# Finer hand-off of the second graph layer's rows to the gathers: four leading blocks interleaved chunk by chunk over four PSUM banks, with nine store phases on four semaphores

A Trainium2 kernel in raw Bass, reviewed for correctness before it was run.

## The reference

~~~python
import numpy as np
import jax
import jax.numpy as jnp
def _softmax(x, axis=-1):
    return jax.nn.softmax(x, axis=axis)
def _gelu(x):
    return jax.nn.gelu(x, approximate=True)
def _silu(x):
    return jax.nn.silu(x)
def _sigmoid(x):
    return jax.nn.sigmoid(x)
def _layernorm(x, axis=-1, eps=1e-05):
    m = jnp.mean(x, axis=axis, keepdims=True)
    v = jnp.var(x, axis=axis, keepdims=True)
    return (x - m) / jnp.sqrt(v + eps)
def _scatter_add(tgt, idx, src, axis=0):
    return tgt.at[idx].add(src)
def _segment_sum(src, seg, n):
    return jax.ops.segment_sum(src, seg, n)
kernel_name = 'mk_gnn_ffn_d1_gnn_r8_190ec1'
def setup_inputs(seed: int=0):
    np.random.seed(seed)
    _w = jnp.asarray
    def _rec_inputs():
        import jax
        import jax.numpy as jnp
        _gk = jax.random.key(seed)
        x = -0.0002117 + 1 * jax.random.normal(jax.random.fold_in(_gk, 1), (12500, 256), jnp.float32)
        _s = jax.random.randint(jax.random.fold_in(_gk, 2), (100000,), 0, 12500, jnp.int32)
        _d = jax.random.randint(jax.random.fold_in(_gk, 3), (100000,), 0, 12500, jnp.int32)
        _loop = jnp.arange(12500, dtype=jnp.int32)
        src = jnp.concatenate([_s, _d, _loop])
        dst = jnp.concatenate([_d, _s, _loop])
        _o = jnp.argsort(dst, stable=True)
        src = src[_o]
        dst = dst[_o]
        edge_weight = jax.random.uniform(jax.random.fold_in(_gk, 12), (212500,), jnp.float32, 0.0, 1)
        return (x, src, dst, edge_weight)
    x, src, dst, edge_weight = _rec_inputs()
    def _L0_gnn_setup():
        import jax, jax.numpy as jnp
        import numpy as np
        N = 12500
        E = 400000
        F = 256
        EPS = 1e-05
        def _spmm_plus_eye(rows, cols, vals, X):
            msgs = vals[:, None] * X[cols]
            agg = jax.ops.segment_sum(msgs, rows, num_segments=N)
            return agg + X
        def _batchnorm_relu(x, gamma, beta):
            mean = jnp.mean(x, axis=0)
            var = jnp.mean(jnp.square(x - mean), axis=0)
            xn = (x - mean) * jax.lax.rsqrt(var + EPS)
            return jax.nn.relu(xn * gamma + beta)
        key = jax.random.key(seed)
        k1, k2, k3, k4, k5, k6 = jax.random.split(key, 6)
        stdv = 1.0 / np.sqrt(F)
        return {'feature': jax.random.normal(k1, (N, F), dtype=jnp.float32), 'rows': jax.random.randint(k2, (E,), 0, N, dtype=jnp.int32), 'cols': jax.random.randint(k3, (E,), 0, N, dtype=jnp.int32), 'vals': jax.random.uniform(k4, (E,), dtype=jnp.float32), 'W1': jax.random.uniform(k5, (F, F), jnp.float32, -stdv, stdv), 'W2': jax.random.uniform(k6, (F, F), jnp.float32, -stdv, stdv), 'gamma': jnp.ones((F,), jnp.float32), 'beta': jnp.zeros((F,), jnp.float32)}
    _L0_gnn_all = _L0_gnn_setup()
    _L0_gnn_in = {k: v for k, v in _L0_gnn_all.items() if k in ('W1', 'W2', 'gamma', 'beta')}
    del _L0_gnn_all
    def _L0_ffn_setup():
        import jax, jax.numpy as jnp
        import numpy as np
        NUM_EXPERTS = 8
        TOP_K = 2
        B, S, D = (8, 1024, 256)
        def _moe(tokens, router_w, w1, b1, w2, b2):
            N = tokens.shape[0]
            E = router_w.shape[0]
            logits = tokens.astype(jnp.float32) @ router_w.astype(jnp.float32).T
            probs = jax.nn.softmax(logits, axis=-1)
            rw, re = jax.lax.top_k(probs, TOP_K)
            if TOP_K > 1:
                rw = rw / jnp.maximum(rw.sum(-1, keepdims=True), 1e-12)
            rw = rw.astype(tokens.dtype)
            combine = jnp.zeros((N, E), tokens.dtype).at[jnp.arange(N)[:, None], re].set(rw)
            out = tokens
            for e in range(E):
                h = jax.nn.gelu(tokens @ w1[e] + b1[e], approximate=False)
                y = h @ w2[e] + b2[e]
                out = out + combine[:, e:e + 1] * y
            return out
        key = jax.random.key(seed)
        ks = jax.random.split(key, 4)
        scale = 1.0 / np.sqrt(D).astype(np.float32)
        return {'input_embeddings': jax.random.normal(ks[0], (B, S, D), jnp.float32), 'router_w': jax.random.normal(ks[1], (NUM_EXPERTS, D), jnp.float32) * scale, 'w1': jax.random.normal(ks[2], (NUM_EXPERTS, D, D), jnp.float32) * scale, 'b1': jnp.zeros((NUM_EXPERTS, D), jnp.float32), 'w2': jax.random.normal(ks[3], (NUM_EXPERTS, D, D), jnp.float32) * scale, 'b2': jnp.zeros((NUM_EXPERTS, D), jnp.float32)}
    _L0_ffn_all = _L0_ffn_setup()
    _L0_ffn_in = {k: v for k, v in _L0_ffn_all.items() if k in ('router_w', 'w1', 'b1', 'w2', 'b2')}
    del _L0_ffn_all
    return {'x': x, 'src': src, 'dst': dst, 'edge_weight': edge_weight, 'L0_gnn_W1': _L0_gnn_in['W1'], 'L0_gnn_W2': _L0_gnn_in['W2'], 'L0_gnn_gamma': _L0_gnn_in['gamma'], 'L0_gnn_beta': _L0_gnn_in['beta'], 'L0_ffn_router_w': _L0_ffn_in['router_w'], 'L0_ffn_w1': _L0_ffn_in['w1'], 'L0_ffn_b1': _L0_ffn_in['b1'], 'L0_ffn_w2': _L0_ffn_in['w2'], 'L0_ffn_b2': _L0_ffn_in['b2']}
def reference(x, src, dst, edge_weight, L0_gnn_W1, L0_gnn_W2, L0_gnn_gamma, L0_gnn_beta, L0_ffn_router_w, L0_ffn_w1, L0_ffn_b1, L0_ffn_w2, L0_ffn_b2):
    import jax
    import jax.numpy as jnp
    def _L0_gnn_ref(feature, rows, cols, vals, W1, W2, gamma, beta):
        import jax, jax.numpy as jnp
        import numpy as np
        N = 12500
        E = 400000
        F = 256
        EPS = 1e-05
        def _spmm_plus_eye(rows, cols, vals, X):
            msgs = vals[:, None] * X[cols]
            agg = jax.ops.segment_sum(msgs, rows, num_segments=N)
            return agg + X
        def _batchnorm_relu(x, gamma, beta):
            mean = jnp.mean(x, axis=0)
            var = jnp.mean(jnp.square(x - mean), axis=0)
            xn = (x - mean) * jax.lax.rsqrt(var + EPS)
            return jax.nn.relu(xn * gamma + beta)
        support = feature @ W1
        out = _spmm_plus_eye(rows, cols, vals, support)
        out = _batchnorm_relu(out, gamma, beta)
        out = _spmm_plus_eye(rows, cols, vals, out @ W2)
        return out
    def _L0_ffn_ref(input_embeddings, router_w, w1, b1, w2, b2):
        import jax, jax.numpy as jnp
        import numpy as np
        NUM_EXPERTS = 8
        TOP_K = 2
        B, S, D = (8, 1024, 256)
        def _moe(tokens, router_w, w1, b1, w2, b2):
            N = tokens.shape[0]
            E = router_w.shape[0]
            logits = tokens.astype(jnp.float32) @ router_w.astype(jnp.float32).T
            probs = jax.nn.softmax(logits, axis=-1)
            rw, re = jax.lax.top_k(probs, TOP_K)
            if TOP_K > 1:
                rw = rw / jnp.maximum(rw.sum(-1, keepdims=True), 1e-12)
            rw = rw.astype(tokens.dtype)
            combine = jnp.zeros((N, E), tokens.dtype).at[jnp.arange(N)[:, None], re].set(rw)
            out = tokens
            for e in range(E):
                h = jax.nn.gelu(tokens @ w1[e] + b1[e], approximate=False)
                y = h @ w2[e] + b2[e]
                out = out + combine[:, e:e + 1] * y
            return out
        b, s, d = input_embeddings.shape
        tokens = input_embeddings.reshape(b * s, d)
        return _moe(tokens, router_w, w1, b1, w2, b2).reshape(b, s, d)
    x = x + _L0_gnn_ref(_layernorm(x, axis=-1), src, dst, edge_weight, L0_gnn_W1, L0_gnn_W2, L0_gnn_gamma, L0_gnn_beta)
    x = x + _L0_ffn_ref(_layernorm(x, axis=-1)[None], L0_ffn_router_w, L0_ffn_w1, L0_ffn_b1, L0_ffn_w2, L0_ffn_b2)[0]
    return x
_drawn_inputs = setup_inputs
def setup_inputs(seed=0):
    import zlib
    import numpy as np
    out = dict(_drawn_inputs(seed))
    spreads = {'L0_gnn_gamma': (1.0, 0.2),
     'L0_gnn_beta': (0.0, 0.1),
     'L0_ffn_b1': (0.0, 0.675),
     'L0_ffn_b2': (0.0, 0.457)}
    factors = {}
    for name, (base, spread) in spreads.items():
        noise = np.random.default_rng([zlib.crc32(name.encode()), seed]).standard_normal(out[name].shape)
        drawn = base * np.exp(spread * noise) if base else spread * noise
        out[name] = jnp.asarray(drawn.astype(out[name].dtype))
    for name, factor in factors.items():
        out[name] = (out[name] * factor).astype(out[name].dtype)
    return out
~~~

## The kernel before

This version passed the check below.

Parts that the change does not touch are left out, as marked.

~~~python
import concourse.bass as bass
from concourse import mybir
from contextlib import ExitStack
F32 = mybir.dt.float32
FR = mybir.dt.float32r
BF16 = mybir.dt.bfloat16
I32 = mybir.dt.int32
U32 = mybir.dt.uint32
ALU = mybir.AluOpType
ACT = mybir.ActivationFunctionType
AX = mybir.AxisListType
N = 12500
F = 256
E = 212500
P = 128
R = 125
NB = N // R
PE_P = 125
EC = 1700
GC = 5
NG = EC // GC
GE = GC * PE_P
TG, PG = 4, 85
SG = 20
NSG = EC // SG
GS = SG // GC
KC = 17
WP = 4
KM = KC - 1
TB = 10
NT = NB // TB
NMF = NB * KM
NCF = NMF + NT
MAIN = KM * P
FROW = 1856
HI, LO = 13, 8
CG = 85
GB = 60
RW = F + 4
CH = (E + NB * 127) // 128
NCOL = 1760
XB = 10
NX = NB // XB
GE2, JC, JP = 1968, 16, 123
G2 = 108
TAIL = E - (G2 - 1) * GE2
NK = G2 // 2
BE = 2 * GE2
EIGHTH = GE2 // 8
PADN = 2048
STRIDE = KC * P
RMAX = PADN + (NB - 1) * STRIDE + KC * P
ZROW = RMAX + PADN + 8
NDUMP = 5
GFILL = 90
FILL0 = 10
MW = 16 * RW
VC = P + 4
WC = 96
XR = 4
SB = 4
SBS = [(b, SB) for b in range(0, NB - 2 * SB, SB)] + [(b, 2) for b in range(NB - 2 * SB, NB, 2)]
NS = len(SBS)
STARTS = {b: i for i, (b, n) in enumerate(SBS)}
ROWS = {3: 0, 7: 4, 11: 8, 14: 12, 18: 15, 21: 19, NS - 1: 22}
NEXP = 8
EPS = 1e-05
PR = 8
RL = 8
NBB = 3
NDG = 4
PC = 4
PIECES = [(b, k, PC) for b in range(NB) for k in range(0, KM, PC)]
NU = len(PIECES)
EARLY = [(34, 32), (62, 60), (92, 88)]
HPH = [n for _, n in EARLY] + [NB]
SEQ = [(b, k) for p in range(4) for b in range(2) for k in range(p * PC, (PC, 2 * PC, 3 * PC, KC)[p])]
SEQ += [(b, k) for b in range(2, NB) for k in range(KC)]
FIRST = [2 * PC * p for p in range(4)]
WAT = [36 + 4 * q for q in range(2 * WP)]
MAINS = [o for o, (b, k) in enumerate(SEQ) if k < KM]
LR, HR, SRD = 8, 3, 4
GR, GRL, SR, HR2 = 12, 20, 12, 9
IOW = 6
LEAD = 5
TPC = 6
class Own:
    def __init__(self, s):
        self.s, self.n = s, 0
    def done(self, i):
        i.then_inc(self.s, 1)
# ... lines 92 to 103 left out
def terms_free(e, u, r_mm):
    v = [x for x in range(u) if not whole(x)][-HR:]
    if len(v) == HR:
        e.wait_ge(r_mm, v[0] + 1)
def tabs_upto(u):
    return u + 1 + (u + 4 * TB - 1) // (4 * TB)
def tails_upto(b):
    return b + 1 + b // TB + 1
def place_of(c):
    return MAINS[c]
def main_of(o):
    o0 = o // (2 * KC) * 2
    return sum(k < KM for b, k in SEQ[o0 * KC:o]) + o0 * KM
def pairs_before(i):
    return sum(n // 2 for b, n in SBS[:i])
def l2_before(i, ex):
    return NEXP * pairs_before(i) + ex * (SBS[i][1] // 2)
def moe_order(chunks, first, up, down, end):
    flow = [iter(())]
    def tick():
        next(flow[0], None)
    for t in range(NS + 2):
        flow[0] = chunks(t) if t < NS else iter(())
        nxt = first(t - 1, tick) if 1 <= t <= NS else iter(())
        if t >= 2:
            i = t - 2
# ... lines 130 to 142 left out
def build(nc, x, src, dst, ew, W1, W2, gamma, beta, rw, w1, b1, w2, b2, out, force=None):
    h1 = nc.dram_tensor("h1", (N, F), F32, kind="Internal").ap()
    h2 = nc.dram_tensor("h2", (N, F), F32, kind="Internal").ap()
    tabd = nc.dram_tensor("tabd", (P * NCOL, 4), F32, kind="Internal").ap()
    tab_rows = tabd.rearrange("(p c) k -> p (c k)", p=P)
    msgd = nc.dram_tensor("msgd", (ZROW + 1, RW), F32, kind="Internal").ap()
    sbd = nc.dram_tensor("sbd", (1, G2 * GE2), BF16, kind="Internal").ap()
    loopd = [nc.dram_tensor(f"loopd{k}", (N, 1), F32, kind="Internal").ap() for k in range(2)]
    def msg_piece(b, k, n):
        r0 = PADN + b * STRIDE + k * P
        return msgd[r0:r0 + n * P, :].rearrange("(p k) r -> p (k r)", k=n)
    with ExitStack() as ctx:
        def sb(name, shape, dt=F32):
            return ctx.enter_context(nc.sbuf_tensor(name, shape, dt))
        def sem(name):
            return ctx.enter_context(nc.semaphore(name))
        ident = sb("ident", [P, P])
        iota_f = sb("iota_f", [P, P])
        iota_p = sb("iota_p", [P, 1])
        W1s = sb("W1s", [P, 2, F])
# ... lines 163 to 170 left out
        psum = [ctx.enter_context(nc.psum_tensor(f"ps{i}", [P, 512], F32)) for i in range(8)]
# ... lines 172 to 180 left out
        A = Cut(phase.enter_context(nc.sbuf_tensor("A", [P, 34620], F32)))
        def half(n, p=P):
            return A((n + 1) // 2, p).bitcast(BF16)
        SBRF = [half(max(2 * G2 * JC, BE)) for i in range(3)]
        SBR = [t[:, 0:BE] for t in SBRF]
        CUMF = half(BE)
        CUM = [CUMF[0:NB], half(BE, NB)]
        vals = half(G2 * 7 * JC, JP)
        corr = half(G2 * JC, JP)
        VV = [half(VC * JC, JP) for i in range(2)]
# ... lines 191 to 208 left out
        raw = Cut(inner.enter_context(nc.sbuf_tensor("raw", [P, 4 * GE2], F32)))
        rS, rD, rW, rB = (raw(GE2, G2) for i in range(4))
        inner.close()
        OHP = [phase.enter_context(nc.sbuf_tensor(f"OHP{i}", [JP, P * JC], BF16)) for i in range(2)]
        DT = [phase.enter_context(nc.sbuf_tensor(f"DT{i}", [P, 512], FR)) for i in range(8)]
        winH, winL = ([phase.enter_context(nc.sbuf_tensor(f"win{n}{i}", [P, F], FR)) for i in range(3)] for n in "HL")
        winR = [phase.enter_context(nc.sbuf_tensor(f"winR{i}", [P, F], F32)) for i in range(3)]
# ... lines 216 to 294 left out
        acc = phase.enter_context(nc.sbuf_tensor("acc", [P, NB * F], F32))
        XW = 19520
        X0 = inner.enter_context(nc.sbuf_tensor("X0", [P, XW], F32))
# ... lines 298 to 342 left out
        def sem_1(name):
            return one_way.enter_context(nc.semaphore(name))
# ... lines 345 to 357 left out
        def pool_begin(e):
            e.iota(iota_f[:, :].bitcast(I32), pattern=[[1, P]], base=0, channel_multiplier=0).then_inc(cst, 1)
            e.iota(iota_p[:, :].bitcast(I32), pattern=[[0, 1]], base=0, channel_multiplier=1).then_inc(cst, 1)
            e.memset(ident[:, :], 0.0).then_inc(cst, 1)
            e.memset(ones, 1.0).then_inc(cst, 1)
            e.wait_ge(cst, 4)
            e.affine_select(out=ident[:, :], in_=ident[:, :], compare_op=ALU.not_equal, fill=1.0,
                            base=0, pattern=[[-1, P]], channel_multiplier=1).then_inc(cst, 1)
            e.affine_select(out=lowT, in_=ones, compare_op=ALU.is_gt, fill=0.0,
                            base=0, pattern=[[1, P]], channel_multiplier=-1).then_inc(cst, 1)
            e.memset(zrow, 0.0).then_inc(cst, 1)
        def sp_begin(e):
# ... lines 370 to 375 left out
            def load_x(i):
                if i >= XR:
                    e.wait_ge(st_x[i % XR], 32 * (i // XR))
                both(e, lnx[i % XR], rows10(x, i), ld_x[i % XR])
            for i in range(XR):
                load_x(i)
            e.wait_ge(cst, 7)
            for r0 in (0, RMAX):
                e.dma_start(msgd[r0:r0 + PADN, :].rearrange("(p k) r -> p k r", p=P),
                            zrow[:, 0:RW].rearrange("p (o r) -> p o r", o=1).broadcast_to([P, PADN // P, RW])).then_inc(fillm, 16)
            e.dma_start(msgd[RMAX + PADN:ZROW + 1, :], zrow[0:ZROW + 1 - RMAX - PADN, 0:RW]).then_inc(fillm, 16)
            for k in range(2):
                e.dma_start(loopd[k].rearrange("(p n) o -> p (n o)", p=R), zrow[0:R, 0:NB]).then_inc(fillm, 16)
# ... lines 389 to 439 left out
        def dve_begin(e, own):
# ... lines 441 to 462 left out
            ready()
            e.scalar_tensor_tensor(rS, rB, -float(R), rS, ALU.mult, ALU.add).then_inc(edg, 1)
            e.wait_ge(edg, 1)
            for p in range(8):
# ... lines 467 to 481 left out
        def dve_constants(e, own):
# ... lines 483 to 518 left out
            for k in range(2):
                S = rhsS[k].rearrange("p (s v) -> p s v", v=WC)
# ... lines 521 to 566 left out
        def dve_norm(e, own, i):
            a = lnx[i % XR]
            e.wait_ge(ld_x[i % XR], 32 * (i // XR + 1))
            if i:
                e.wait_ge(ln_ab, i)
# ... lines 572 to 590 left out
        def h1_stored(e):
            for k in range(XR):
                e.wait_ge(st_x[k], 32 * len(range(k, NX, XR)))
        def dve_sums(e, own, k):
            B, C = SBR[k % 3][0:NB], CUM[k % 2]
# ... lines 596 to 606 left out
        def dve_counts(e, own, k):
            C = CUM[k % 2]
# ... lines 609 to 619 left out
        def dve_cells(e, own, k):
            B, C = SBR[k % 3][0:NB], CUM[k % 2]
            S = rhsS[k % 2].rearrange("p (s v) -> p s v", v=WC)
# ... lines 623 to 654 left out
        def dve_place(e, own, g):
            s_ = slice((g % 2) * JC, (g % 2 + 1) * JC)
            V = VV[g % 2].rearrange("p (h c l) -> p h c l", h=8, l=2)
# ... lines 658 to 678 left out
        def dve_record(e, own, g):
            q = psum[1][:, 0:VC]
            M = msg[g % 3].rearrange("p (t r k) -> p r t k", r=4, k=RW)
# ... lines 682 to 691 left out
            e.wait_ge(own.s, own.n)
            e.scalar_tensor_tensor(idxI[g % 4], idf[g][:, 0:4], float(RMAX), iota4, ALU.min, ALU.add).then_inc(recd, 1)
        def dve_rank(e, own, k):
            dve_sums(e, own, k)
# ... lines 696 to 727 left out
        def pe_select(e, k, s_):
            B, C = SBR[k % 3], CUM[k % 2]
            S = rhsS[k % 2].rearrange("p (s v) -> p s v", v=WC)
# ... lines 731 to 740 left out
        def pe_place(e, g):
            O = OHP[g % 2][:, :].rearrange("p (h q l) -> p h q l", q=P, l=2)
            V = VV[g % 2].rearrange("p (h c l) -> p h c l", h=8, l=2)
# ... lines 744 to 761 left out
        def pe_expand(e, g, t):
# ... lines 763 to 766 left out
            D = DT[u % 8]
# ... lines 768 to 809 left out
        def act_messages(e):
# ... lines 811 to 826 left out
            def scale(g, n0, n1):
                M = msg[g % 3].rearrange("p (t k) -> p t k", k=RW)
# ... lines 829 to 857 left out
        def pool_messages(e):
# ... lines 859 to 866 left out
            for k in range(3):
                e.memset(msg[k].rearrange("p (t k) -> p t k", k=RW)[:, :, F + 3], 0.0).then_inc(msgz, 1)
            split(0)
            split(1)
            for g in range(G2):
# ... lines 872 to 878 left out
                for t in range(4):
# ... lines 880 to 884 left out
                    e.indirect_dma_start(msgd, bass.IndirectOffsetOnAxis(ap=idxI[g % 4][:, t:t + 1], axis=0),
                                         msg[g % 3][:, t * 4 * RW:(t + 1) * 4 * RW], None).then_inc(scat[t], 16)
            e.wait_ge(vio, 2)
            for k in range(2):
                e.indirect_dma_start(loopd[k], bass.IndirectOffsetOnAxis(ap=loopI[:, k:k + 1], axis=0), loopD[:, k, :], None).then_inc(scat[k], 16)
        def sp_messages(e):
# ... lines 891 to 901 left out
            def fill(b):
                r0 = PADN + b * STRIDE + FROW
                e.dma_start(msgd[r0:r0 + STRIDE - FROW, :].rearrange("(p k) r -> p (k r)", k=4), zrow[0:(STRIDE - FROW) // 4]).then_inc(fillm, 16)
            e.wait_ge(r0c, 1)
            h1_stored(e)
# ... lines 907 to 965 left out
        def dve_verdict(e, own):
            def ready():
                e.wait_ge(own.s, own.n)
            def worst(col, of, limit, op=ALU.max, beyond=ALU.is_gt):
                own.done(e.tensor_reduce(vtmp, of, AX.X, op))
                ready()
# ... lines 972 to 987 left out
            ready()
            worst(4, tmpv[:, 0:G2 - 2], 4 * 129)
            worst(5, base[:, G2:G2 + 1], KC * P - 3)
            worst(6, base[:, G2:G2 + 1], FROW, ALU.min, ALU.is_lt)
            starts = r0z[0:1, :].rearrange("p (g k) -> p g k", k=2)[:, :, 0]
            own.done(e.tensor_tensor(tmpv[0:1, 0:G2 - 2], starts[:, 2:G2], starts[:, 0:G2 - 2], ALU.subtract))
            ready()
            own.done(e.tensor_reduce(vtmp[0:1, :], tmpv[0:1, 0:G2 - 2], AX.X, ALU.min))
            ready()
            own.done(e.tensor_scalar(viol[0:1, 11:12], vtmp[0:1, :], float(P), None, ALU.is_lt))
            ready()
            for i, (g, n) in enumerate(EARLY):
                worst(8 + i, base[:, g:g + 1], PIECES[i + 1][1] * P, ALU.min, ALU.is_lt)
                first = r0z[0:1, 0:2 * g].rearrange("p (g k) -> p g k", k=2)[:, :, 0]
                own.done(e.tensor_reduce(vtmp[0:1, :], first, AX.X, ALU.max))
                ready()
                own.done(e.scalar_tensor_tensor(viol[0:1, 11:12], vtmp[0:1, :], float(n * R - 64), viol[0:1, 11:12], ALU.is_gt, ALU.add))
                ready()
            own.done(e.tensor_reduce(vtmp, base[:, GFILL:GFILL + 1], AX.X, ALU.max))
            ready()
            e.tensor_scalar(viol[0:NB, 7:8], vtmp, float(FROW - 4), None, ALU.is_gt).then_inc(vio, 1)
            e.wait_ge(vsum, 2)
            own.done(e.tensor_reduce(flagf, psum[0][0:1, 0:12], AX.X, ALU.add))
# ... lines 1011 to 1022 left out
            e.wait_ge(evc, 16 * G2)
            e.tensor_scalar(flagI, flagf, 1.0, None, ALU.min).then_inc(flg, 1)
        def pe_verdict(e):
            e.wait_ge(vio, 1)
# ... lines 1027 to 1030 left out
            e.wait_ge(vio, 3)
            e.matmul(psum[0][0:1, 0:12], ones[:, 0:1], viol, start=True, stop=True).then_inc(vsum, 1)
            e.wait_ge(vio, 4)
            e.matmul(psum[0][:, 16:16 + NB + 1], ones[0:NB, :], tailL, start=True, stop=True).then_inc(vsum, 1)
            e.wait_ge(vio, 5)
            e.transpose(psum[0][0:R, 128:128 + NB], loopT[0], ident[0:NB, 0:NB]).then_inc(vsum, 1)
        def pe_dense1_y(e, i, aT):
            b0, n = SBS[i]
            for k in range(2):
                q = 2 + (4 * i + k) % 6
                if 4 * i + k >= 6:
                    o = 4 * i + k - 6
                    e.wait_ge(*((d1_cp, 2 * (o // 4) + o % 4 + 1) if o % 4 < 2 else (d1_y, 2 * (o // 4) + o % 4 - 1)))
                for j in range(n):
                    m = e.transpose(psum[q][:, j * R:(j + 1) * R], acc[0:R, (b0 + j) * F + k * P:(b0 + j) * F + (k + 1) * P], ident[0:R, 0:R])
                m.then_inc(d1_tr, 1)
            e.wait_ge(d1_cp, 2 * (i + 1))
            for m_ in range(2):
                q = 2 + (4 * i + 2 + m_) % 6
                o = 4 * i + 2 + m_ - 6
                if o >= 0:
                    e.wait_ge(*((d1_cp, 2 * (o // 4) + o % 4 + 1) if o % 4 < 2 else (d1_y, 2 * (o // 4) + o % 4 - 1)))
                for k in range(2):
                    m = e.matmul(psum[q][:, 0:n * R], W1s[:, k, m_ * P:(m_ + 1) * P], aT[:, k * 512:k * 512 + n * R],
# ... lines 1055 to 1072 left out
        def dve_bn(e, own):
            e.wait_ge(d1_bs, 2 * NS)
            for m_ in range(2):
                own.done(e.bn_aggr(bn[:, 20 + 2 * m_:22 + 2 * m_], bst[:, m_, :]))
# ... lines 1077 to 1088 left out
        def act_bn(e, aT):
            e.wait_ge(bnv, 1)
            e.activation(bn[:, 8:10], bn[:, 6:8], ACT.Sqrt).then_inc(bn_rt, 1)
            e.wait_ge(bnv, 2)
            e.wait_ge(d1_mm, 2 * NS)
            for i, (b0, n) in enumerate(SBS):
                if i >= 2:
# ... lines 1096 to 1099 left out
        def pe_bn(e, aT):
            e.wait_ge(d1_y, 2 * NS)
            for i, (b0, n) in enumerate(SBS):
                e.wait_ge(d1_h, 2 * (i + 1))
# ... lines 1104 to 1111 left out
                    m.then_inc(d1_bt, 1)
        def dve_rows(e):
            for i, (b0, n) in enumerate(SBS):
                e.wait_ge(d1_h, 2 * (i + 1))
                for h in range(0, n, 2):
                    w = pairs_before(i) + h // 2
                    e.wait_ge(d1_bt, w + 1)
                    e.tensor_copy(acc_b(b0 + h, 2), psum[w % 8][0:R, :]).then_inc(d1_hc, 1)
        def h2_stored(e, p):
            n0, n1 = HPH[p - 1] if p else 0, HPH[p]
            ends = [b + n for b, n in SBS]
            stores = sum(n0 < x <= n1 for x in ends) + sum(n0 < ends[i] <= n1 for i in ROWS)
            e.wait_ge(st_h[p], 32 * len(range(p, NX, XR)) + 16 * stores)
        def sp_rows(e):
            for i, (b0, n) in enumerate(SBS):
                to = st_h[sum(b0 >= x for x in HPH)]
                e.wait_ge(d1_hc, pairs_before(i) + n // 2)
                e.dma_start(rows3(h2, b0, n)[0:112], acc_b(b0, n).rearrange("p (b f) -> p b f", f=F)[0:112]).then_inc(to, 16)
                if i in ROWS:
                    a, m = SBS[ROWS[i]][0], b0 + n - SBS[ROWS[i]][0]
                    e.dma_start(rows3(h2, a, m)[112:R], acc_b(a, m).rearrange("p (b f) -> p b f", f=F)[112:R]).then_inc(to, 16)
        class Read:
            def __init__(self, stack):
                def st(name, n, dt=F32):
                    return stack.enter_context(nc.sbuf_tensor(name, [P, n], dt))
                aT0 = st("aT0", 1024)
                with ExitStack() as first:
                    self.L = [first.enter_context(nc.sbuf_tensor(f"L{i}", [P, PC * RW], F32)) for i in range(LR)]
                    self.tail = [first.enter_context(nc.sbuf_tensor(f"tail{i}", [P, RW], F32)) for i in range(2)]
# ... lines 1141 to 1150 left out
            def of(self, u):
                b, k, n = PIECES[u]
                L3 = self.L[u % LR].rearrange("p (k r) -> p k r", r=RW)[:, 0:n, :]
                H = self.mH[terms_slot(u)][:, 0:n * F].rearrange("p (k f) -> p k f", f=F)
                low = self.low[u % LR].rearrange("p (k r) -> p k r", r=RW)[:, 0:n, 0:F]
                return n, L3, H, low, self.S[u % SRD][:, 0:n * R].rearrange("p (k f) -> p k f", f=R)
        def selected(e, u):
            v = split_upto(u, whole)
            if whole(u):
                e.wait_ge(r_sela, u + 1 - v)
            else:
                e.wait_ge(r_sel, v)
        def acc_load(e, i):
            both(e, acc_b(i * XB, XB).rearrange("p (b f) -> p b f", f=F), rows3(h1, i * XB, XB), ld_a[i % 2])
        def sp_read(e, B):
            for u, (b, k, n) in enumerate(PIECES):
                if k == 2 * PC and b == 0:
                    acc_load(e, 0)
                if k == 0 and b % XB == XB // 2 and b + XB < NB:
                    acc_load(e, b // XB + 1)
                if u >= LR:
                    e.wait_ge(r_tab, tabs_upto(u - LR))
                    e.wait_ge(r_mm, u - LR + 1)
                e.dma_start(B.L[u % LR][:, 0:n * RW],
                            msg_piece(b, k, n)).then_inc(ldm[u % LR], 16)
        def act_read(e, B):
            def high(u):
                n, L3, H, Lo, S3 = B.of(u)
                e.wait_ge(ldm[u % LR], 16 * (u // LR + 1))
                if whole(u):
                    if u >= SRD:
                        e.wait_ge(r_mm, u - SRD + 1)
                    if u == 1:
                        e.wait_ge(r_sel, 1)
                    for k in range(n):
                        e.activation(S3[:, k, :], iota_f[:, 0:R], ACT.Square, bias=L3[:, k, F + 1:F + 2], scale=-1.0).then_inc(r_sq, 1)
                    e.wait_ge(r_sq, sum(PIECES[x][2] for x in range(u + 1) if whole(x)))
                    e.activation(S3, S3.bitcast(F32), ACT.Relu, bias=B.one, scale=-1.0).then_inc(r_sela, 1)
                    return
# ... lines 1190 to 1206 left out
        def pool_read(e, B):
# ... lines 1208 to 1215 left out
            for u, (b, k, n) in enumerate(PIECES):
                _, L3, H, Lo, S3 = B.of(u)
                if k == 0 and b % TB == 2 and 2 <= b // TB + 1 < NT:
                    fetch(b // TB + 1)
                e.wait_ge(ldm[u % LR], 16 * (u // LR + 1))
                if not whole(u):
                    e.wait_ge(r_hi, split_upto(u, whole))
                    terms_free(e, u, r_mm)
                    e.tensor_tensor(Lo[:, 0:1, :], L3[:, 0:1, 0:F], H[:, 0:1, :].bitcast(F32), ALU.subtract).then_inc(r_lop, 1)
                selected(e, u)
                e.tensor_copy(tab3[:, b * KM + k:b * KM + k + n, :], L3[:, :, F:F + 3]).then_inc(r_tab, 1)
                if k == PC and b % TB == 0:
                    j = b // TB
                    e.wait_ge(t_gat[j % 2], 16 * (G2 + 1 + j // 2 + 1))
                    e.tensor_copy(tab3[:, NMF + j, :], B.tail[j % 2][:, F:F + 3]).then_inc(r_tab, 1)
        def dve_read(e, B, own):
            own.done(e.tensor_copy(B.iota, iota_f[:, 0:R].rearrange("p (a b) -> p a b", b=5)))
            own.done(e.memset(B.one, 1.0))
            e.wait_ge(own.s, own.n)
            def parts(u):
                n, L3, H, Lo, S3 = B.of(u)
                if whole(u):
                    return
                e.wait_ge(ldm[u % LR], 16 * (u // LR + 1))
                if u >= SRD:
                    e.wait_ge(r_mm, u - SRD + 1)
# ... lines 1242 to 1247 left out
            def tail(j):
                T = B.tail[j % 2]
# ... lines 1250 to 1262 left out
            for u, (b, k, n) in enumerate(PIECES):
# ... lines 1264 to 1269 left out
                if k + n == KM:
                    e.wait_ge(r_mm, u + 1)
                    e.wait_ge(ld_a[b // XB % 2], 32 * (b // XB // 2 + 1))
                    e.scalar_tensor_tensor(acc_b(b), acc_b(b), own1[:, b:b + 1], psum[b % 2][0:R, 0:F], ALU.mult, ALU.add).then_inc(r_add, 1)
                if k == PC and b and b in STARTS:
                    dve_dense1_y(e, STARTS[b] - 1)
            dve_dense1_y(e, NS - 1)
        def pe_read(e, B):
            for u, (b, k0, n) in enumerate(PIECES):
                _, L3, H, Lo, S3 = B.of(u)
                q = b % 2
                selected(e, u)
                e.wait_ge(ldm[u % LR], 16 * (u // LR + 1))
                if k0 == 0 and b >= 2:
                    e.wait_ge(r_add, b - 1)
# ... lines 1285 to 1308 left out
        class Last:
            def __init__(self, stack):
                def split(name, n):
                    return stack.enter_context(nc.sbuf_tensor(name, [P, n], FR))
                cut = Cut(stack.enter_context(nc.sbuf_tensor("X1", [P, 8200], F32)))
# ... lines 1314 to 1325 left out
                gcut = Cut(stack.enter_context(nc.sbuf_tensor("G1", [P, (GRL - 2) * F], F32)))
                self.G = [gcut(F) for i in range(GRL - 2)] + [W1s[:, k, :] for k in range(2)]
                self.S2 = [split(f"s2{i}", R) for i in range(SR)]
                self.iota = stack.enter_context(nc.sbuf_tensor("iota6", [P, R // 5 * IOW], F32))
# ... lines 1330 to 1342 left out
        def pool_last(e, B):
            def tail(j):
                if j >= 2:
                    e.wait_ge(g_mm, TB * KC * (j - 1))
                e.indirect_dma_start(B.tailG[j % 2], None, h2, bass.IndirectOffsetOnAxis(ap=tab3[:, NMF + j, 0:1].bitcast(I32), axis=0)
                                     ).then_inc(t_gat[j % 2], 16)
            def gather(c):
                if c >= GRL:
                    if whole2(c - GRL):
                        e.wait_ge(g_mm, place_of(c - GRL) + 1)
                    else:
                        e.wait_ge(g_lo, split_upto(c - GRL, whole2))
                b, k = SEQ[place_of(c)]
                m = b * KM + k
                of = h2 if c >= FIRST[3] else h2[0:HPH[sum(c >= x for x in FIRST) - 1] * R, :]
                e.indirect_dma_start(B.G[c % GRL], None, of, bass.IndirectOffsetOnAxis(ap=tab3[:, m, 0:1].bitcast(I32), axis=0)
                                     ).then_inc(gatl[c % GRL], 16)
            for c in range(NMF):
                if c in FIRST:
                    h2_stored(e, FIRST.index(c))
                if c == FIRST[3] or c >= TB * KM and c % (TB * KM) == 4:
                    if c == FIRST[3]:
                        e.wait_ge(idxr, 2)
                    tail(c // (TB * KM))
                gather(c)
        def iota5(B):
            return B.iota[:, :].rearrange("p (a b) -> p a b", b=IOW)[:, :, 0:5]
        def dve_prepare(e, B, o):
            b, k = SEQ[o]
            c, m = main_of(o), b * KM + k
            if o >= SR:
                e.wait_ge(g_mm, o - SR + 1)
            e.tensor_scalar(B.S2[o % SR][:, :].rearrange("p (a b) -> p a b", b=5), iota5(B), tab3[:, m, 1:2] if k < KM else tailD[:, b:b + 1],
                            None, ALU.is_equal).then_inc(g_sel, 1)
            if k == KM:
# ... lines 1378 to 1388 left out
        def act_prepare(e, B, o):
            b, k = SEQ[o]
            c, m = main_of(o), b * KM + k
            if k == KM:
                j = b // TB
                if b % TB == 0:
                    e.wait_ge(t_gat[j % 2], 16 * (G2 + 1 + NT // 2 + j // 2 + 1))
                    if j >= 2:
                        e.wait_ge(g_mm, TB * KC * (j - 1))
                    e.activation(B.tailH[j % 2][:, :], B.tailG[j % 2], ACT.Identity, scale=tab3[:, NMF + j, 2:3]).then_inc(t_hi, 1)
                return
            e.wait_ge(gatl[c % GRL], landed(c))
            w_ = tab3[:, m, 2:3]
            if whole2(c):
                e.activation(B.G[c % GRL], B.G[c % GRL], ACT.Identity, scale=w_).then_inc(g_hi, 1)
                return
            if c >= HR2:
                e.wait_ge(g_mm, place_of(c - HR2) + 1)
            e.activation(B.gH[c % HR2][:, :], B.G[c % GRL], ACT.Identity, scale=w_).then_inc(g_hi, 1)
        def pe_chunk(e, B, o):
            b, k = SEQ[o]
            c = main_of(o)
            q = b % 2
            Sc = B.S2[o % SR][:, :]
            if k == 0 and b >= 2:
                e.wait_ge(g_add, b - 1)
            e.wait_ge(g_sel, o + 1)
            if k == KM:
                j = b // TB
                e.wait_ge(t_hi, NT + j + 1)
                e.matmul(psum[q][0:R, 0:F], Sc, B.tailH[j % 2][:, :], start=False, stop=False)
                e.wait_ge(t_sel, tails_upto(NB - 1) + j + 1)
                e.matmul(psum[q][0:R, 0:F], Sc, B.tailL[j % 2][:, :], start=False, stop=True).then_inc(g_mm, 1)
                return
            e.wait_ge(g_hi, c + 1)
            if whole2(c):
                m = e.matmul(psum[q][0:R, 0:F], Sc.bitcast(F32), B.G[c % GRL], start=k == 0, stop=False)
            else:
                e.matmul(psum[q][0:R, 0:F], Sc, B.gH[c % HR2][:, :], start=k == 0, stop=False)
                e.wait_ge(g_lo, split_upto(c, whole2))
                m = e.matmul(psum[q][0:R, 0:F], Sc, B.gL[c % HR2][:, :], start=False, stop=False)
            m.then_inc(g_mm, 1)
        def sp_last(e, B, zsrc):
            def rows(i, to, of, s_):
                b0, n = SBS[i]
                both(e, to[:, 0:n * F].rearrange("p (b f) -> p b f", f=F), rows3(of, b0, n), s_)
# ... lines 1435 to 1451 left out
            for k in range(4):
                e.wait_ge(st_o[k], 32 * len(range(k, NS, 4)))
        def pe_last(e, B, gathered):
            def chunks(t):
# ... lines 1456 to 1459 left out
            def first(i, tick):
                b0, n = SBS[i]
                Zs, C, TT = B.Z(i), B.comb[i % 2], B.tT
                if gathered:
                    e.wait_ge(g_add, b0 + n)
                else:
                    e.wait_ge(ld_z[i % 4], 32 * (i // 4 + 1))
# ... lines 1467 to 1515 left out
            def up(i, ex, tick):
                n = SBS[i][1]
                H, L = B.tH[i % 2], B.tL[i % 2]
# ... lines 1519 to 1535 left out
            def down(i, ex, tick):
                n = SBS[i][1]
                H, L = B.hH[ex % 2], B.hL[ex % 2]
# ... lines 1539 to 1634 left out
        def dve_last(e, B, own, gathered):
# ... lines 1636 to 1649 left out
            def chunks(t):
                b0, n = SBS[t]
                for o in range(b0 * KC, (b0 + n) * KC) if gathered else ():
                    b, k = SEQ[o]
                    if o + LEAD < NB * KC:
                        dve_prepare(e, B, o + LEAD)
                    if o in WAT:
                        weights(WAT.index(o))
                    if k == KC - 1:
                        a = B.Zb[t % 4][:, (b - b0) * F:(b - b0 + 1) * F]
                        e.wait_ge(ld_z[t % 4], 32 * (t // 4 + 1))
                        e.wait_ge(g_mm, o + 1)
                        e.scalar_tensor_tensor(a, a, own1[:, b:b + 1], psum[b % 2][0:R, 0:F], ALU.mult, ALU.add).then_inc(g_add, 1)
                    yield
            def first(i, tick):
                b0, n = SBS[i]
                Zs, X, C, rt = B.Z(i), B.xt, B.comb[i % 2], B.rt
                v = small[0:R, 570:598]
                tick()
                yield
                e.wait_ge(ld_xt, 32 * (i + 1))
                for h in range(0, n, 2):
# ... lines 1672 to 1707 left out
                L = bank(i, "lg")[0:R, 0:8 * n].rearrange("p (b e) -> p b e", e=8)
# ... lines 1709 to 1789 left out
        GSR, LAG = 6, 4
# ... lines 1791 to 1931 left out
        def dve_general_slots(e, own):
# ... lines 1933 to 1946 left out
            def slots(g):
# ... lines 1948 to 1964 left out
                if g >= 4:
                    e.wait_ge(gsc[r], 16 * GC * (g // 4))
                e.scalar_tensor_tensor(gposI[:, r * GC:(r + 1) * GC], Bb, float(NCOL), C, ALU.mult, ALU.add).then_inc(gslt, 1)
            e.wait_ge(base_, 1)
            e.wait_ge(recz, 1)
# ... lines 1970 to 2010 left out
        def pool_general_map(e):
            scattered_general(e)
            for k in range(2):
                if k:
                    e.wait_ge(gbm, 1)
                e.iota(ci, pattern=[[1, half]], base=k * half, channel_multiplier=0).then_inc(gio, 1)
        def pe_general_map(e):
            e.wait_ge(slr, NG)
# ... lines 2019 to 2024 left out
        def dve_general_map(e, own):
            e.wait_ge(rnk, NG)
            for k in range(2):
# ... lines 2028 to 2032 left out
                for h in range(2):
                    at = k * half + h * 440
                    e.tensor_scalar(bkI[0:1, at:at + 440], psum[1 + h][0:1, 0:440], -1.0, float(F), ALU.add, ALU.mult).then_inc(gbk, 1)
            e.wait_ge(gbk, 4)
            e.wait_ge(gtab, 16)
            e.tensor_copy(gtab3[:, :, 3].bitcast(I32), gtab3[:, :, 0]).then_inc(gti, 1)
            e.wait_ge(gti, 1)
        def pool_general_sum(e, a, hd):
            e.wait_ge(gti, 1)
            if a:
                for p in range(4):
                    h2_stored(e, p)
            for c in range(CH):
                if a or c >= GR:
                    o = a * CH + c - GR if c >= GR else CH
                    e.wait_ge(ga_mm, o + 1 if c >= GR else CH)
                e.indirect_dma_start(gG[c % GR], None, hd, bass.IndirectOffsetOnAxis(ap=gtab3[:, c, 3:4].bitcast(I32), axis=0)
                                     ).then_inc(gat[c % GR], 16)
        def pe_general_sum(e, a):
            for c in range(CH):
                o = a * CH + c
                e.wait_ge(gat[c % GR], 16 * (a * len(range(c % GR, CH, GR)) + c // GR + 1))
                e.wait_ge(ga_sel, o + 1)
                if c >= PR or a:
                    e.wait_ge(ga_add, o - PR + 1 if c >= PR else a * CH)
                e.matmul(psum[c % PR][0:R, 0:F], gS[c % GSR], gG[c % GR], start=True, stop=True).then_inc(ga_mm, 1)
        def dve_general_sum(e, a):
            regs = {}
            for k in range(2):
                e.wait_ge(ld_a[k], 32 * (NX // 2))
            if a:
                e.wait_ge(d1_hc, pairs_before(NS))
            def add(c):
                o = a * CH + c
# ... lines 2067 to 2078 left out
            for c in range(CH + LAG):
                if c < CH:
                    o = a * CH + c
                    if c >= GSR or a:
                        e.wait_ge(ga_mm, o - GSR + 1 if c >= GSR else a * CH)
                    e.tensor_scalar(gS[c % GSR], iota_f[:, 0:R], gtab3[:, c, 1:2], gtab3[:, c, 2:3], ALU.is_equal, ALU.mult).then_inc(ga_sel, 1)
                if c >= LAG:
# ... lines 2086 to 2089 left out
        RB = Read(stack)
# ... lines 2091 to 2093 left out
        LB = Last(stack)
        stack.close()
        def branch(e, ordered, general):
            e.wait_ge(flg, 1)
            e.wait_ge(pre_c, 3)
            e.wait_ge(ld_W, 48)
            v = nc.values_load(flagI, engines=[e.engine], min_val=0, max_val=1,
                               skip_runtime_bounds_check_because="a minimum with 1 of a count")
            with e.If(v == 0):
                ordered(e)
            with e.Else():
                general(e)
        def quiet(e, add_sem, n):
            for p in range(4):
                h2_stored(e, p)
            e.wait_ge(d1_bt, pairs_before(NS))
            e.wait_ge(add_sem, n)
        block = ctx.enter_context(nc.Block())
        @block.sync
        def _(e):
            sp_begin(e)
            sp_messages(e)
            def ordered(e):
# ... lines 2117 to 2120 left out
            def general(e):
                sp_general(e)
                sp_rows(e)
                sp_general_end(e)
                e.wait_ge(st_z, 32 * NS)
                sp_last(e, LB, h1)
            branch(e, ordered, general)
        @block.scalar
        def _(e):
            act_begin(e)
            act_messages(e)
            def ordered(e):
                act_read(e, RB)
                e.wait_ge(r_tab, NU + NT)
                act_bn(e, RB.aT)
                e.wait_ge(idxr, 1)
                act_last(e, LB, True)
            def general(e):
# ... lines 2139 to 2141 left out
                act_bn(e, g_aT)
                e.wait_ge(st_z, 32 * NS)
                act_last(e, LB, False)
            branch(e, ordered, general)
        @block.vector
        def _(e):
# ... lines 2148 to 2156 left out
                dve_norm(e, own, i)
                dve_messages_begin(e, own, i)
            dve_messages(e, own)
            dve_verdict(e, own)
            def ordered(e):
                own = Own(own_f)
                dve_read(e, RB, own)
                dve_bn(e, own)
                e.wait_ge(r_tab, NU + NT)
                e.tensor_copy(tab3[:, 0:2 * KM, 0].bitcast(I32), tab3[:, 0:2 * KM, 0]).then_inc(idxr, 1)
                dve_rows(e)
                e.tensor_copy(tab3[:, 2 * KM:, 0].bitcast(I32), tab3[:, 2 * KM:, 0]).then_inc(idxr, 1)
                dve_last(e, LB, own, True)
            def general(e):
                own = Own(own_g)
                dve_general_edges(e, own)
                dve_general_base(e, own)
                dve_general_slots(e, own)
                dve_general_map(e, own)
                dve_general_sum(e, 0)
                for i in range(NS):
                    dve_dense1_y(e, i)
                dve_bn(e, own)
                dve_rows(e)
                dve_general_sum(e, 1)
                e.wait_ge(st_z, 32 * NS)
                dve_last(e, LB, own, False)
            branch(e, ordered, general)
        @block.tensor
        def _(e):
# ... lines 2187 to 2189 left out
            def ordered(e):
                pe_read(e, RB)
                pe_bn(e, RB.aT)
                e.wait_ge(d1_hc, pairs_before(NS))
                pe_last(e, LB, True)
            def general(e):
# ... lines 2196 to 2210 left out
        def _(e):
            pool_begin(e)
            pool_messages(e)
            def ordered(e):
                pool_read(e, RB)
                e.wait_ge(idxr, 1)
                pool_last(e, LB)
            def general(e):
# ... lines 2219 to 2223 left out
_INS = ["x", "src", "dst", "edge_weight", "L0_gnn_W1", "L0_gnn_W2", "L0_gnn_gamma", "L0_gnn_beta",
        "L0_ffn_router_w", "L0_ffn_w1", "L0_ffn_b1", "L0_ffn_w2", "L0_ffn_b2"]
def kernel(**inputs):
# ... lines 2227 to 2231 left out
    for name in _INS:
        a = np.ascontiguousarray(inputs[name])
        arrays[f"in_{name}"] = a
        args.append(nc.dram_tensor(f"in_{name}", a.shape, mybir.dt.from_np(a.dtype), kind="ExternalInput").ap())
    out = nc.dram_tensor("out_0", (N, F), F32, kind="ExternalOutput").ap()
# ... lines 2237 to 2240 left out
~~~

## The change

The second sparse product gathers rows of `h2`, and it can begin before all of `h2` is stored because each block's records are ordered by the column they read. This version interleaves the first four blocks chunk by chunk instead of the first two piece by piece. It reads their records so that one chunk is 128 consecutive records, and splits the stores of `h2` into nine phases so that the first gathers need only 12 blocks. The four open sums get a PSUM bank each, the nine phases share the four store semaphores in turn, and the verdict checks the new prefixes for the four leading blocks.

~~~diff
--- before.py
+++ after.py
@@ -1,4 +1,5 @@
+import itertools
 import concourse.bass as bass
 from concourse import mybir
 from contextlib import ExitStack
 F32 = mybir.dt.float32
@@ -61,9 +62,9 @@
 SB = 4
 SBS = [(b, SB) for b in range(0, NB - 2 * SB, SB)] + [(b, 2) for b in range(NB - 2 * SB, NB, 2)]
 NS = len(SBS)
 STARTS = {b: i for i, (b, n) in enumerate(SBS)}
-ROWS = {3: 0, 7: 4, 11: 8, 14: 12, 18: 15, 21: 19, NS - 1: 22}
+ROWS = {2: 0, 4: 3, 6: 5, 8: 7, 11: 9, 14: 12, 18: 15, 21: 19, NS - 1: 22}
 NEXP = 8
 EPS = 1e-05
 PR = 8
 RL = 8
@@ -71,15 +72,16 @@
 NDG = 4
 PC = 4
 PIECES = [(b, k, PC) for b in range(NB) for k in range(0, KM, PC)]
 NU = len(PIECES)
-EARLY = [(34, 32), (62, 60), (92, 88)]
-HPH = [n for _, n in EARLY] + [NB]
-SEQ = [(b, k) for p in range(4) for b in range(2) for k in range(p * PC, (PC, 2 * PC, 3 * PC, KC)[p])]
-SEQ += [(b, k) for b in range(2, NB) for k in range(KC)]
-FIRST = [2 * PC * p for p in range(4)]
+EARLY = [(1, 11, 12), (2, 19, 20), (3, 26, 28), (4, 34, 36), (6, 49, 48), (8, 62, 60), (10, 79, 76), (12, 92, 88)]
+HPH = [n for _, _, n in EARLY] + [NB]
+SEQ = [(b, k) for k in range(KC) for b in range(SB)]
+SEQ += [(b, k) for b in range(SB, NB) for k in range(KC)]
+FIRST = [0] + [SB * k for k, _, _ in EARLY]
 WAT = [36 + 4 * q for q in range(2 * WP)]
 MAINS = [o for o, (b, k) in enumerate(SEQ) if k < KM]
+BEFORE = list(itertools.accumulate([0] + [int(k < KM) for b, k in SEQ]))
 LR, HR, SRD = 8, 3, 4
 GR, GRL, SR, HR2 = 12, 20, 12, 9
 IOW = 6
 LEAD = 5
@@ -111,10 +113,11 @@
     return b + 1 + b // TB + 1
 def place_of(c):
     return MAINS[c]
 def main_of(o):
-    o0 = o // (2 * KC) * 2
-    return sum(k < KM for b, k in SEQ[o0 * KC:o]) + o0 * KM
+    return BEFORE[o]
+def bank_of(b):
+    return b if b < SB else b % 2
 def pairs_before(i):
     return sum(n // 2 for b, n in SBS[:i])
 def l2_before(i, ex):
     return NEXP * pairs_before(i) + ex * (SBS[i][1] // 2)
@@ -149,8 +152,10 @@
     sbd = nc.dram_tensor("sbd", (1, G2 * GE2), BF16, kind="Internal").ap()
     loopd = [nc.dram_tensor(f"loopd{k}", (N, 1), F32, kind="Internal").ap() for k in range(2)]
     def msg_piece(b, k, n):
         r0 = PADN + b * STRIDE + k * P
+        if b < SB:
+            return msgd[r0:r0 + n * P, :].rearrange("(k p) r -> p k r", p=P)
         return msgd[r0:r0 + n * P, :].rearrange("(p k) r -> p (k r)", k=n)
     with ExitStack() as ctx:
         def sb(name, shape, dt=F32):
             return ctx.enter_context(nc.sbuf_tensor(name, shape, dt))
@@ -995,10 +1000,10 @@
             own.done(e.tensor_reduce(vtmp[0:1, :], tmpv[0:1, 0:G2 - 2], AX.X, ALU.min))
             ready()
             own.done(e.tensor_scalar(viol[0:1, 11:12], vtmp[0:1, :], float(P), None, ALU.is_lt))
             ready()
-            for i, (g, n) in enumerate(EARLY):
-                worst(8 + i, base[:, g:g + 1], PIECES[i + 1][1] * P, ALU.min, ALU.is_lt)
+            for k, g, n in EARLY:
+                own.done(e.scalar_tensor_tensor(viol[0:SB, 8:9], base[0:SB, g:g + 1], float(k * P), viol[0:SB, 8:9], ALU.is_lt, ALU.add))
                 first = r0z[0:1, 0:2 * g].rearrange("p (g k) -> p g k", k=2)[:, :, 0]
                 own.done(e.tensor_reduce(vtmp[0:1, :], first, AX.X, ALU.max))
                 ready()
                 own.done(e.scalar_tensor_tensor(viol[0:1, 11:12], vtmp[0:1, :], float(n * R - 64), viol[0:1, 11:12], ALU.is_gt, ALU.add))
@@ -1117,15 +1122,20 @@
                     w = pairs_before(i) + h // 2
                     e.wait_ge(d1_bt, w + 1)
                     e.tensor_copy(acc_b(b0 + h, 2), psum[w % 8][0:R, :]).then_inc(d1_hc, 1)
         def h2_stored(e, p):
-            n0, n1 = HPH[p - 1] if p else 0, HPH[p]
             ends = [b + n for b, n in SBS]
-            stores = sum(n0 < x <= n1 for x in ends) + sum(n0 < ends[i] <= n1 for i in ROWS)
-            e.wait_ge(st_h[p], 32 * len(range(p, NX, XR)) + 16 * stores)
+            stores = 0
+            for q in range(p % XR, p + 1, XR):
+                n0, n1 = HPH[q - 1] if q else 0, HPH[q]
+                stores += sum(n0 < x <= n1 for x in ends) + sum(n0 < ends[i] <= n1 for i in ROWS)
+            e.wait_ge(st_h[p % XR], 32 * len(range(p % XR, NX, XR)) + 16 * stores)
         def sp_rows(e):
             for i, (b0, n) in enumerate(SBS):
-                to = st_h[sum(b0 >= x for x in HPH)]
+                p = sum(b0 >= x for x in HPH)
+                if p >= XR and b0 in HPH:
+                    h2_stored(e, p - XR)
+                to = st_h[p % XR]
                 e.wait_ge(d1_hc, pairs_before(i) + n // 2)
                 e.dma_start(rows3(h2, b0, n)[0:112], acc_b(b0, n).rearrange("p (b f) -> p b f", f=F)[0:112]).then_inc(to, 16)
                 if i in ROWS:
                     a, m = SBS[ROWS[i]][0], b0 + n - SBS[ROWS[i]][0]
@@ -1170,10 +1180,10 @@
                     acc_load(e, b // XB + 1)
                 if u >= LR:
                     e.wait_ge(r_tab, tabs_upto(u - LR))
                     e.wait_ge(r_mm, u - LR + 1)
-                e.dma_start(B.L[u % LR][:, 0:n * RW],
-                            msg_piece(b, k, n)).then_inc(ldm[u % LR], 16)
+                to = B.L[u % LR][:, 0:n * RW]
+                e.dma_start(to.rearrange("p (k r) -> p k r", r=RW) if b < SB else to, msg_piece(b, k, n)).then_inc(ldm[u % LR], 16)
         def act_read(e, B):
             def high(u):
                 n, L3, H, Lo, S3 = B.of(u)
                 e.wait_ge(ldm[u % LR], 16 * (u // LR + 1))
@@ -1353,16 +1363,16 @@
                     else:
                         e.wait_ge(g_lo, split_upto(c - GRL, whole2))
                 b, k = SEQ[place_of(c)]
                 m = b * KM + k
-                of = h2 if c >= FIRST[3] else h2[0:HPH[sum(c >= x for x in FIRST) - 1] * R, :]
+                of = h2 if c >= FIRST[-1] else h2[0:HPH[sum(c >= x for x in FIRST) - 1] * R, :]
                 e.indirect_dma_start(B.G[c % GRL], None, of, bass.IndirectOffsetOnAxis(ap=tab3[:, m, 0:1].bitcast(I32), axis=0)
                                      ).then_inc(gatl[c % GRL], 16)
             for c in range(NMF):
                 if c in FIRST:
                     h2_stored(e, FIRST.index(c))
-                if c == FIRST[3] or c >= TB * KM and c % (TB * KM) == 4:
-                    if c == FIRST[3]:
+                if c == FIRST[-1] or c >= TB * KM and c % (TB * KM) == 4:
+                    if c == FIRST[-1]:
                         e.wait_ge(idxr, 2)
                     tail(c // (TB * KM))
                 gather(c)
         def iota5(B):
@@ -1407,12 +1417,12 @@
             e.activation(B.gH[c % HR2][:, :], B.G[c % GRL], ACT.Identity, scale=w_).then_inc(g_hi, 1)
         def pe_chunk(e, B, o):
             b, k = SEQ[o]
             c = main_of(o)
-            q = b % 2
+            q = bank_of(b)
             Sc = B.S2[o % SR][:, :]
-            if k == 0 and b >= 2:
-                e.wait_ge(g_add, b - 1)
+            if k == 0 and b >= SB:
+                e.wait_ge(g_add, b - SB + 1 if b < SB + 2 else b - 1)
             e.wait_ge(g_sel, o + 1)
             if k == KM:
                 j = b // TB
                 e.wait_ge(t_hi, NT + j + 1)
@@ -1658,9 +1668,9 @@
                     if k == KC - 1:
                         a = B.Zb[t % 4][:, (b - b0) * F:(b - b0 + 1) * F]
                         e.wait_ge(ld_z[t % 4], 32 * (t // 4 + 1))
                         e.wait_ge(g_mm, o + 1)
-                        e.scalar_tensor_tensor(a, a, own1[:, b:b + 1], psum[b % 2][0:R, 0:F], ALU.mult, ALU.add).then_inc(g_add, 1)
+                        e.scalar_tensor_tensor(a, a, own1[:, b:b + 1], psum[bank_of(b)][0:R, 0:F], ALU.mult, ALU.add).then_inc(g_add, 1)
                     yield
             def first(i, tick):
                 b0, n = SBS[i]
                 Zs, X, C, rt = B.Z(i), B.xt, B.comb[i % 2], B.rt
@@ -2039,9 +2049,9 @@
             e.wait_ge(gti, 1)
         def pool_general_sum(e, a, hd):
             e.wait_ge(gti, 1)
             if a:
-                for p in range(4):
+                for p in range(len(HPH) - XR, len(HPH)):
                     h2_stored(e, p)
             for c in range(CH):
                 if a or c >= GR:
                     o = a * CH + c - GR if c >= GR else CH
@@ -2103,9 +2113,9 @@
                 ordered(e)
             with e.Else():
                 general(e)
         def quiet(e, add_sem, n):
-            for p in range(4):
+            for p in range(len(HPH) - XR, len(HPH)):
                 h2_stored(e, p)
             e.wait_ge(d1_bt, pairs_before(NS))
             e.wait_ge(add_sem, n)
         block = ctx.enter_context(nc.Block())
@@ -2162,11 +2172,11 @@
                 own = Own(own_f)
                 dve_read(e, RB, own)
                 dve_bn(e, own)
                 e.wait_ge(r_tab, NU + NT)
-                e.tensor_copy(tab3[:, 0:2 * KM, 0].bitcast(I32), tab3[:, 0:2 * KM, 0]).then_inc(idxr, 1)
+                e.tensor_copy(tab3[:, 0:SB * KM, 0].bitcast(I32), tab3[:, 0:SB * KM, 0]).then_inc(idxr, 1)
                 dve_rows(e)
-                e.tensor_copy(tab3[:, 2 * KM:, 0].bitcast(I32), tab3[:, 2 * KM:, 0]).then_inc(idxr, 1)
+                e.tensor_copy(tab3[:, SB * KM:, 0].bitcast(I32), tab3[:, SB * KM:, 0]).then_inc(idxr, 1)
                 dve_last(e, LB, own, True)
             def general(e):
                 own = Own(own_g)
                 dve_general_edges(e, own)
~~~

## The check

The check is the build for the chip, then a run in the instruction-level simulator with its race detector on. The run must end, and the outputs must be finite and agree with the reference within bounds. The ways it can end:

A. it passes
B. a data race: two accesses to the same memory (SBUF, PSUM or DRAM) that nothing orders, a PSUM bank conflict among them
C. a semaphore race: a wait that different increments can meet, or an increment or clear that is not ordered with a wait and can change what the wait sees
D. deadlock or hang: instructions wait on each other for ever, whether the build finds the cycle, the simulator stops, or the run times out
E. NaN or inf turns up in an output or on the way
F. wrong values: finite, but they differ from the reference by more than the check allows
G. a read of memory that was never written or still holds another tile's data, or an access out of bounds
H. the build refuses the kernel: no space, an operand or instruction that the hardware rules do not allow, or a check of the builder such as low-precision accumulation
I. the chip stops the program with an error

## The review, before the run

**PSUM banks 2 and 3 (new use).**
- `bank_of(b)` gives blocks 0..3 banks 0..3. Earlier users are the pair copies `psum[w % 8]`, and PE enters `pe_last` only after `d1_hc` reaches `pairs_before(NS)`.
- Later users are the MoE stages. `chunks(0)` covers o = 0..67, and at t = 0 there is no `first`. `first(0)` opens on PE with `e.wait_ge(g_add, b0 + n)`, which is 4, so DVE has read all four banks.
- Reuse by later blocks: b=4 waits `g_add` 1 (bank 0), b=5 waits 2 (bank 1), b=6 waits 5, b=7 waits 6. Each matches the previous owner of its bank.
- The four open groups lie in different banks, so one group's `start=k == 0` cannot clear another's written-bits (the Trainium skill, "PSUM — Partial Sum Buffer").

**Store semaphores.**
- `HPH` is 12, 20, 28, 36, 48, 60, 76, 88, 100. Every value is an `SBS` boundary, and each phase ends with exactly one `ROWS` entry (i = 2, 4, 6, 8, 11, 14, 18, 21, 26).
- Phase 0 makes three stores plus one remainder store, so `stores` is 4. Phase 4 adds another 3+1 on the same semaphore.
- Before phase p ≥ 4, SP runs `h2_stored(e, p - XR)` at b0 = 36, 48, 60, 76, 88. Increments of a later phase therefore cannot stand in for an earlier one.
- Pool waits for phases 0..8 in order, so a read of `h2[0:HPH[p]*R]` has every lower phase behind it.
- `quiet` and `pool_general_sum` now wait for phases 5..8, which have residues 1, 2, 3, 0. Those are the final totals of all four semaphores.

**Prefix safety.**
- `FIRST` is 0, 4, 8, 12, 16, 24, 32, 40, 48. Chunk k holds records k·128 to k·128+127 because `msg_piece` uses `(k p) r -> p k r` for b < 4. The test `base < k * P` is therefore the right bound.
- With about 18.5 non-loop records per group per block, the expected values are 204 against 128, 352/256, 481/384, 630/512, 907/768, 1148/1024, 1463/1280 and 1704/1536. The closest is about 3.7 deviations away.
- The last column read is about 115.8·g. That gives 1273 of 1500 rows, 5672 of 6000 and 10650 of 11000; the other five phases also fit. A failed test only selects the general path.
- `viol[0:SB, 8:9]` is now read and added to. Its initial zero comes from lines not shown. The PE sum over 128 partitions already needed those zeros, since column 11 is written on partition 0 only. The following `ready()` orders one trip's update before the next.

**Read phase.** Source and destination are both [128, 4, 260]. `tab3`, the one-hot and the features come from the same `L3`, so the sum and the second pass see one consistent permutation.

**Index conversion.** The first conversion covers 64 columns, and every c < 64 has m < 64. The rest and the tails are converted before `idxr` reaches 2, which Pool awaits at c = 48.

**Deadlock.**
- Gather 20 waits for chunk 0. PE reaches that chunk after all row copies, and those do not depend on Pool's gathers.
- Tail 0 is issued at c = 48 and used at o = 64. Block 0 comes first among the four tail chunks, so `b % TB == 0` still prepares the tail before its users.
- `tail(2)` waits for 170 products, which is blocks 0..9 in the new order too.
- DVE at o = 64 prepares 69, which needs `g_mm` 58. DVE then adds at 64..67, so PE's wait at o = 68 can be met.
- `BEFORE` counts the main chunks before o. `place_of`, the `GRL`, `HR2` and `SR` rings and `g_hi` at c + 1 all follow the same order.

**Buffers.** `G[18]` and `G[19]` are `W1s`, whose last reads precede `idxr` 1 through `d1_bs`. The other slots were already filled during batch norm.

**Numerics.** The order of addition changes.

**Least trust.** The weight staging in `sp_last` and `weights` is not shown. The first adds move from o = 28 and 33 to 64..67, behind all of the `WAT` steps. If SP held weight loads back on `g_add`, this would hang; nothing visible suggests it does. The shared store semaphores come second.

Chances: A 0.85, B 0.04, C 0.03, D 0.03, E 0.01, F 0.02, G 0.01, H 0.01, I 0.00.

Forecast: A.

## The result

The version passed the check. It also gave the right result on a Trainium2 chip.

## Which parts matter

Each of these was run through the same check:

- the change without its part at lines 1174 to 1364 (from `e.dma_start(B.L[u % LR][:, 0:n * RW],`) of the kernel before: failed with a data race ("RaceCondition: Single-core race (core 0) / READ(h2) without proper synchronization with prior op WRITE(h2) that updates st_x0 to 304, but this READ only waited on st_x0 >= 160. Both are SDMA packets (numbered per (queue, engine) ring, over the whole run, in the order their producers registered them): prior is packets on HWDGE queue of SP (qSPDynamicHW) engines 0,1,2,3,4,5,6,7,8,9,10,11,12,13,14,15 (#753 on engine 0); current is packet #456 on SWDGE queue 0 (qPoolDynamic) engine 0: different DMA queues, and nothing but a waited semaphore orders packets ac")
- the change without its part at lines 1411 to 1662 (from `q = b % 2`) of the kernel before: deadlocked ("DeadlockException: Deadlock detected! / simulate(): machine quiescent with 6 timeline(s) still parked — deadlock: /   core 0 I-10283: parked on SemWait { wait: SyncWait { sync_type: semaphore, id: 245, ant_name: Some("g_mm"), wait_mode: sem_ge_imm, wait_value: Some(4), wait_reg: None }, receive_overhead_ns: 8 }")

## Why

**Why four sums can be open at once.** `SEQ` now starts with (0,0), (1,0), (2,0), (3,0), and none of blocks 0..3 gets its last product before o = 64. `bank_of(b)` gives each its own bank, so one group's `start=k == 0` leaves the other three alone. The wait `e.wait_ge(g_add, b - SB + 1 if b < SB + 2 else b - 1)` starts only at block 4 and names the previous owner of the bank: 1, 2, 5, 6 for blocks 4 to 7.

The run without the `q = b % 2` part decides the wait. In code order, PE meets its wait first, in `pe_chunk` at o = 2, where the old line asks `g_add` for b - 1 = 1. DVE's first add, which gives that count, comes at o = 64.

Before the add, DVE must prepare o = 14, which needs `g_mm` 14 - 12 + 1 = 3. That third product is the one PE is holding at o = 2. PE waits for DVE and DVE waits for PE, with `g_mm` at 2.

The printed waiter wants `g_mm` 4. It is not the wait printed in `dve_prepare`, which would already stop at 3. Among the other printed waits, ACT at c = 12 or Pool at c = 23 could ask for 4, depending on `whole2`, which is not printed; which it was is not shown. Old banks combined with the new wait were not run.

**Why the gathers see finished rows of `h2`.** `FIRST` is 0, 4, 8, 12, 16, 24, 32, 40, 48. Before its last entry a gather names only `h2[0:HPH[...] * R, :]`, and Pool has called `h2_stored` for that phase and every lower one. The whole of `h2`, and tail 0, wait for `FIRST[-1]` = 48.

In the run without the part at lines 1174 to 1364, `FIRST[3]` stays, and now means chunk 12. The numbers in the report agree. Phase 0 on `st_x0` ends at 32·3 + 16·4 = 160. Phase 4 brings it to 224 and phase 8 to 320, so 304 lies in phase 8.

A read of the whole of `h2` with only 160 behind it is tail 0 or one of gathers 12 to 15. Which of these was reported is not shown.

That part also holds the reshaped destination in `sp_read`. The run reached the race on `h2` first, so what the old flat destination alone would do is not settled.

**Nine phases on four semaphores.** `h2_stored` sums the phases p % 4, p % 4 + 4, and so on up to p. SP calls `h2_stored(e, p - XR)` before the first store of phases 4 to 8, so a later phase cannot fill an earlier phase's count. The Trainium skill, "DMA: Bandwidth & Descriptors", warns of exactly this when transfers in flight share a semaphore. Leaving that wait out was not run.

**Prefixes and layout.** For b < SB, `"(k p) r -> p k r"` makes chunk k the records k·128 to k·128 + 127, which is what the test `float(k * P)` against `base` assumes. With the old `(p k)` layout chunk 0 would hold every fourth of 512 records, and could reach past the first 1500 rows. Not run.

**Index conversion.** The first conversion covers `SB * KM` = 64 columns. Had it stayed at 32, blocks 2 and 3 could have been gathered before their indices were integers. Not run.

**Which branch ran.** Both failures lie in the ordered branch: `g_mm` is its semaphore, and the general gathers first wait for 320 on that store semaphore. So in those two runs, the verdict let the ordered branch through. Whether any run used the general branch is not shown, nor how close other inputs come to failing the prefix test.

## On a chip

This version gave the right result on a Trainium2 chip for the input that ran there; that does not show that every timing would give it. A simulator pass does not time the chip, and by the Trainium skill, "PSUM — Partial Sum Buffer", an accumulation group that clears another's bits raises no error, so only the comparison with the reference would show it. Other inputs, and the general branch on a chip, rest on nothing shown.

## The review in hindsight

The review forecast a pass and was right. Two steps decided it.

The first was the bank hand-over with numbers: "b=4 waits `g_add` 1 (bank 0), b=5 waits 2 (bank 1), b=6 waits 5, b=7 waits 6", together with the check that DVE's preparation of 69 needs only `g_mm` 58 before the adds at 64..67. The run with the old banks and the old wait deadlocked, and by the code it is the old wait that PE cannot pass.

The second was the store count: four stores in phase 0, the guard `h2_stored(e, p - XR)`, and Pool's phases in order. The 160 in the race report is the total that follows from its count.

It handled the move from `FIRST[3]` to `FIRST[-1]` only through its effect, "which Pool awaits at c = 48". It did not say that `FIRST[3]` had silently become 12, which is the point one of the runs turned on. The conclusion was still correct.

The place it trusted least, the weight staging that is not printed, caused no failure. No real flaw.

## What to carry to other kernels

When more accumulations are held open together, recompute every wait that frees a bank: a wait that suited two open sums deadlocked here once four were interleaved, because its increment moved behind products the waiter itself must issue. When a list of phases grows, look for every fixed index into it, since an entry that meant "the last" can come to mean an early one and let a read run ahead of its stores. When phases share a DMA semaphore, check that a phase is not issued until the earlier phase on that semaphore has landed.
